# A change to a kernel

A Trainium2 kernel in raw Bass. Each change is traced through the code before it is run; then its result is given, and at the end why.

## The inputs

The reference program's inputs, by name, type and shape:

~~~text
x: float32 [6250, 64]
src: int32 [200000]
dst: int32 [200000]
edge_attr_64: float32 [200000, 64]
edge_weight1: float32 [200000, 1]
L0_gnn_Wa: float32 [64, 64]
L0_gnn_att_w: float32 [128, 1]
L0_gnn_Wg: float32 [64, 64]
L0_gnn_gate_w: float32 [192, 1]
L1_gnn_eng: float32 [64]
L1_gnn_enb: float32 [64]
L1_gnn_eW1: float32 [64, 256]
L1_gnn_eb1: float32 [256]
L1_gnn_eW2: float32 [256, 64]
L1_gnn_eb2: float32 [64]
L1_gnn_Wq: float32 [3, 64, 64]
L1_gnn_bq: float32 [3, 64]
L1_gnn_Wkn: float32 [3, 64, 64]
L1_gnn_bkn: float32 [3, 64]
L1_gnn_Wke: float32 [3, 64, 64]
L1_gnn_bke: float32 [3, 64]
L1_gnn_Wvn: float32 [3, 64, 64]
L1_gnn_bvn: float32 [3, 64]
L1_gnn_Wve: float32 [3, 64, 64]
L1_gnn_bve: float32 [3, 64]
L1_gnn_Wself: float32 [3, 64, 64]
L1_gnn_bself: float32 [3, 64]
L1_gnn_Wih: float32 [3, 64, 64]
L1_gnn_bih: float32 [3, 64]
L1_gnn_Whh: float32 [3, 64, 64]
L1_gnn_bhh: float32 [3, 64]
L1_gnn_Wout: float32 [3, 64, 64]
L1_gnn_bout: float32 [3, 64]
L1_gnn_n1g: float32 [3, 64]
L1_gnn_n1b: float32 [3, 64]
L1_gnn_n2g: float32 [3, 64]
L1_gnn_n2b: float32 [3, 64]
L1_gnn_mW1: float32 [3, 64, 256]
L1_gnn_mb1: float32 [3, 256]
L1_gnn_mW2: float32 [3, 256, 64]
L1_gnn_mb2: float32 [3, 64]
L1_gnn_ng: float32 [64]
L1_gnn_nb: float32 [64]
~~~

## The kernel

This version passes the check below. Parts that the changes do not touch are left out, as marked.

~~~python
import concourse.bass as bass
from concourse import mybir
from contextlib import ExitStack
P = 128
N = 6250
E = 200000
D = 64
H = 8
HD = D // H
L = 3
HID = 4 * D
C = 56
NCH = 28
T = C * NCH
EP = P * T
NT = 49
NPR = (NT + 1) // 2
NP = 2 * NPR * P
# ... lines 19 to 23 left out
NB = len(BLK)
PAIRS = C // 2
PT = C // 8
BIG = 1e30
R0 = 3 + 2 * D
# ... lines 29 to 34 stand in the diff
NTW, NLW = 19, 30
A_DVE = 3 * NB
B_PE, B_ACT, B_DVE = 11, 8, 5
HALVES = (range(0, 3), range(3, NB))
PD_RP, PD_END = 8, 9
# ... lines 40 to 43 left out
def build(nc, A, out):
    f32, bf16, i32 = mybir.dt.float32, mybir.dt.bfloat16, mybir.dt.int32
    ALU, ACT, AX = mybir.AluOpType, mybir.ActivationFunctionType, mybir.AxisListType
# ... lines 47 to 54 left out
    qexp = dram("qexp", (EP + NP, D))
    st0 = dram("st0", (EP + 1 + P, R0))
    st1 = dram("st1", (EP + 1 + P, R1))
# ... lines 58 to 62 left out
    def chunk_rows(t, width, c):
        return t[0:EP, :].rearrange("(p t) w -> p (t w)", p=P)[:, bass.ds(c * (C * width), C * width)]
    src_pt = A["src"].rearrange("(p t) -> p t", p=P)
    ew_pt = A["edge_weight1"].rearrange("(p t) o -> p (t o)", p=P)
    with ctx:
        def sbx(stack):
            return lambda name, shape, dt=f32: stack.enter_context(nc.sbuf_tensor(name, shape, dt))
        def sem(name):
            return ctx.enter_context(nc.semaphore(name))
        sb = sbx(ctx)
        ident = sb("ident", [P, P])
        onesD = sb("onesD", [P, P])
        cont = sb("cont", [P, T])
        srcI = sb("srcI", [P, 2, C], i32)
        firstI = sb("firstI", [P, 1], i32)
        endI = sb("endI", [P, NT], i32)
        startI = sb("startI", [P, NT], i32)
        fixI = sb("fixI", [P, 1], i32)
# ... lines 81 to 86 stand in the diff
        MX = sb("MX", [P, V1])
        MXT = sb("MXT", [V1, P])
        MT = sb("MT", [V1, P])
        VT = sb("VT", [V1, P])
        sh = sb("sh", [V1, 2, P])
# ... lines 92 to 94 left out
        wide = sb("wide", [P, 2, V1])
        rfix = sb("rfix", [P, R0])
        wfix = sb("wfix", [P, R0])
        Wkvp = sb("Wkvp", [P, 4 * D])
# ... lines 99 to 107 left out
        PS = ctx.enter_context(nc.psum_tensor("PS", [P, 8, 512], f32))
# ... lines 109 to 118 left out
        waits_sp, waits_pool, waits_pe = sem("waits_sp"), sem("waits_pool"), sem("waits_pe")
# ... lines 120 to 133 left out
        st0_out = [sem(f"st0_out{u}") for u in range(2)]
# ... lines 135 to 139 left out
        u_x, u_dve, u_act, u_pe, u_out = (sem(n) for n in ("u_x", "u_dve", "u_act", "u_pe", "u_out"))
        l_w = sem("l_w")
        l_t = sem("l_t")
        a_x, a_pe, a_dve, a_act, h_out = (sem(n) for n in ("a_x", "a_pe", "a_dve", "a_act", "h_out"))
# ... lines 144 to 150 stand in the diff
        done1 = sem("done1")
        kv_ready = sem("kv_ready")
# ... lines 153 to 159 stand in the diff
        first = ExitStack()
        sb = sbx(first)
        Wcat = sb("Wcat", [D, 132])
        Wa_s = sb("Wa_s", [D, D])
# ... lines 164 to 198 left out
        OHW = NT + P
# ... lines 200 to 235 left out
        rows0 = G0f[:, 0:NT * R0].rearrange("p (t w) -> p t w", t=NT)
# ... lines 237 to 239 left out
        tq0 = S0f[:, (2 * NPR + NT) * D:(2 * NPR + 2 * NT) * D].rearrange("p (t d) -> p t d", t=NT)
        n49 = [S0f[:, 2 * (NPR + NT) * D + NT * k:2 * (NPR + NT) * D + NT * (k + 1)] for k in range(8)]
        xT0 = G0f[:, NT * R0:NT * R0 + NW]
        first.close()
# ... lines 244 to 271 stand in the diff
        block = ctx.enter_context(nc.Block())
        @block.sync
        def _(sp):
            loads = ((dstI[:, :], A["dst"].rearrange("(p t) -> p t", p=P)),
# ... lines 276 to 278 left out
                     (gw2r[:, :], A["gate_w"][D:2 * D, :].rearrange("d o -> o d").broadcast_to([P, D])),
                     (W1raw[0:D, :], A["eW1"]), (W1raw[D:P, :], A["eW1"]),
                     (engc[0:D, :], A["eng"].unsqueeze(1)), (engc[D:P, :], A["eng"].unsqueeze(1)),
                     (enbc[:, :], A["enb"].unsqueeze(1)),
# ... lines 283 to 288 left out
            def load_features(g):
                sp.dma_start(xg[:, :, :], A["x"][bass.ds(g * GN, GN), :].rearrange("(t p) d -> p t d", p=P)).then_inc(n0_x, 16)
            load_features(0)
            def col(l, j, name, s):
                for q in range(2):
                    sp.dma_start(cb[q * D:(q + 1) * D, j:j + 1], A[name][bass.ds(l, 1), :].rearrange("o d -> d o"),
                                 allow_slow_non_contiguous=True).then_inc(s, 16)
            def mat(l, dst, name, s, rows=slice(0, D)):
                sp.dma_start(dst, A[name][bass.ds(l, 1), rows, :].rearrange("o a b -> (o a) b")).then_inc(s, 16)
            def table_weights(l):
                for j, name in ((N1G, "n1g"), (N1B, "n1b")):
                    col(l, j, name, l_t)
                for q in range(2):
# ... lines 302 to 309 stand in the diff
            sp.dma_start(s2exp[0:EP, :].rearrange("(p k t) o -> p k (t o)", p=P, k=4),
# ... lines 311 to 319 stand in the diff
            def store_tables(g):
                sp.wait_ge(n0_act, 4 * g + 4)
                sp.dma_start(tab0[bass.ds(g * GN, GN), :].rearrange("(t p) w -> p t w", p=P), tg[:, :, 0:W0]).then_inc(n0_tab, 16)
            with sp.Fori(0, NG - 1) as g:
# ... lines 324 to 327 left out
                sp.sem_inc(n0_free, 1)
# ... lines 329 to 337 left out
            def loads(c, u, index):
                if index:
                    sp.wait_ge(seen0, c + 1)
                    sp.dma_start(srcI[:, u, :], src_pt[:, bass.ds(c * C, C)]).then_inc(idx0[u], 16)
                sp.wait_ge(xe_free, c + 1)
                sp.dma_start(xe[:, u, :, :].rearrange("p c d -> p (c d)"), chunk_rows(A["edge_attr_64"], D, c)).then_inc(xe_in[u], 16)
                sp.wait_ge(done0, c + 1)
                sp.dma_start(ewC[:, u, :], ew_pt[:, bass.ds(c * C, C)]).then_inc(in0[u], 16)
                sp.dma_start(s2C[:, u, :], chunk_rows(s2exp, 1, c)).then_inc(in0[u], 16)
                sp.dma_start(chunk_rows(qexp, D, c).rearrange("p (k n) -> p k n", k=8),
                             zeros[:, :].unsqueeze(1).broadcast_to([P, 8, C * D // 8])).then_inc(zq, 16)
# ... lines 349 to 354 left out
            for u in range(2):
                sp.wait_ge(st0_out[u], 16 * (NCH // 2 + 1))
# ... lines 357 to 360 left out
            sp.wait_ge(zq, 16 * NCH)
            sp.wait_ge(ea_out, 16 * (NCH + 1))
            sp.dma_start(nX, x1Td[:, :]).then_inc(a_x, 16)
            sp.wait_ge(a_x, 16)
            with sp.Fori(0, L) as l:
# ... lines 366 to 368 left out
                for q in range(2):
                    rows = slice(q * D, (q + 1) * D)
# ... lines 371 to 379 left out
                for k in range(NB):
                    hold(sp, waits_sp, a_dve, l * A_DVE + 2 * NB + k + 1)
# ... lines 382 to 386 left out
                hold(sp, waits_sp, q_put, (l + 1) * (16 * NT))
                hold(sp, waits_sp, q_first, (l + 1) * 16)
                sp.dma_start(qexp[0:EP, :].rearrange("(p t) d -> p t d", p=P)[:, 0, :], qb[:, :]).then_inc(q_done, 16)
                hold(sp, waits_sp, q_done, (l + 1) * 16)
                hold(sp, waits_sp, h_out, (l + 1) * 32)
                for k in range(2):
                    hold(sp, waits_sp, a_out[k], (l + 1) * (16 * ((NB + 1 - k) // 2)))
                with sp.Fori(0, NCH // 2) as i:
                    for u in range(2):
# ... lines 396 to 405 stand in the diff
                table_weights(l + 1)
                hold(sp, waits_sp, b_dve, (l + 1) * (B_DVE * NB) + 1)
            for q in range(2):
                for j, name in ((NGC, "ng"), (NBC, "nb")):
                    sp.dma_start(cb[q * D:(q + 1) * D, j:j + 1], A[name].unsqueeze(1), allow_slow_non_contiguous=True).then_inc(c_x, 16)
# ... lines 411 to 418 left out
        def _(pool):
# ... lines 420 to 425 left out
            for first, w in ((0, NT), (NT, P)):
                last = nc.gpsimd.iota(rep[:, first * C:(first + w) * C].rearrange("p (w c) -> p w c", c=C),
                                      [[1, w], [0, C]], base=0, channel_multiplier=0, **exact)
            last.then_inc(pool_c, 1)
# ... lines 430 to 443 left out
            nc.gpsimd.indirect_dma_start(out=rfix[:, 0:W0], out_offset=None, in_=tab0[:, :],
                                         in_offset=IND(ap=firstI[:, 0:1], axis=0)).then_inc(s2_first, 16)
            pool.wait_ge(p_dve, 6)
            pool.wait_ge(idx0[1], 16)
            gathers(1, G0, tab0, lambda t: got0[1])
            with pool.Fori(1, NCH // 2) as i:
                for u in range(2):
# ... lines 451 to 459 stand in the diff
                nc.gpsimd.indirect_dma_start(out=st[:, :], out_offset=IND(ap=fixI[:, 0:1], axis=0),
                                             in_=wfix[:, 0:R], in_offset=None).then_inc(f_put, 16)
                hold(pool, waits_pool, f_put, o * 16 + 16)
# ... lines 463 to 469 stand in the diff
                        hold(pool, waits_pool, a_dve, l * A_DVE + 2 * NB + j // 8 + 1)
                    nc.gpsimd.indirect_dma_start(out=qexp[:, :], out_offset=IND(ap=startI[:, j:j + 1], axis=0),
                                                 in_=q_all[:, j, :], in_offset=None).then_inc(q_put, 16)
                hold(pool, waits_pool, q_dram, l * 16 + 16)
                nc.gpsimd.indirect_dma_start(out=qb[:, :], out_offset=None, in_=tabq[:, :],
                                             in_offset=IND(ap=firstI[:, 0:1], axis=0)).then_inc(q_first, 16)
                for k in range(2):
                    hold(pool, waits_pool, a_out[k], (l + 1) * (16 * ((NB + 1 - k) // 2)))
                hold(pool, waits_pool, h_out, (l + 1) * 32)
                with pool.Fori(0, NCH // 2) as i:
                    for u in range(2):
                        c = 2 * i + u
# ... lines 482 to 488 stand in the diff
            pe.wait_ge(w_in, 16 * NWIN)
            pe.wait_ge(p_dve, 2)
            tr(PS[0:D, 6, 0:D], Wa_s[:, :], ident[0:D, 0:D])
            mm(PS[:, 7, 0:1], W1raw[0:D, 0:P], enbc[:, :], start=True, stop=True)
            mm(PS[:, 7, 1:2], W1raw[0:D, P:2 * P], enbc[:, :], start=True, stop=True).then_inc(p_pe, 1)
            pe.wait_ge(p_dve, 4)
            mm(PS[0:D, 6, 64:66], WaT[:, :], attc[:, :], start=True, stop=True).then_inc(p_pe, 1)
            pe.wait_ge(p_dve, 5)
            zb = zw[:, :].bitcast(bf16)
            mm(PS[0:NT, 7, 0:P], zb[:, 0:NT], zb[:, 0:P], start=True, stop=False, skip_group_check=True)
            def degrees(c, u):
                pe.wait_ge(oh_ready, 2 * c + 2)
                for t in range(C):
                    last = mm(PS[0:NT, 7, 0:P], oh[u][:, t, 0:NT], oh[u][:, t, NT:OHW], start=False, stop=False,
                              skip_group_check=True)
                last.then_inc(oh_used, 1)
            pe.sem_inc(n0_free, 1)
            with pe.Fori(0, NG) as g:
                hold(pe, waits_pe, n0_x, 16 * g + 16)
                for j in range(TG):
                    last = tr(PSf[0:D, 2048 + j * P:2048 + (j + 1) * P], xg[:, j, :], ident[:, :])
                last.then_inc(n0_pe, 1)
                degrees(2 * g, 0)
                pe.wait_ge(n0_act, 4 * g + 1)
                for j in range(TG):
                    last = mm(PSf[:, j * 256:j * 256 + 132], xTg[0:D, j * P:(j + 1) * P], Wcat[:, :], start=True, stop=True)
                last.then_inc(n0_pe, 1)
# ... lines 516 to 519 left out
            mm(PS[0:NT, 7, 0:P], zb[:, 0:NT], zb[:, 0:P], start=False, stop=True, skip_group_check=True).then_inc(p_pe, 1)
            pe.wait_ge(n0_act, 4 * NG)
            pe.wait_ge(p_dve, 6)
            mm(PS[0:NT, 1, 0:1], tri[0:NT, 0:NT], cumR[0:NT, P - 1:P], start=True, stop=True).then_inc(p_pe, 1)
# ... lines 524 to 527 left out
            tr(PS[0:V1, 5, 0:P], F2b[:, :], ident[:, :]).then_inc(p_pe, 1)
            pe.wait_ge(p_dve, PD_END)
            def turn(u, s):
                for j in range(4):
                    t = 8 * s + 2 * j
                    last = tr(PS[:, 0, j * P:(j + 1) * P], xe[:, u, t:t + 2, :].rearrange("p a d -> p (a d)"), ident[:, :])
                last.then_inc(m_pe, 1)
            with pe.Fori(0, NCH // 2) as i:
                for u in range(2):
# ... lines 537 to 539 left out
                    for s in range(PT):
                        pe.wait_ge(m_act, 42 * c + (1 if s == 0 else 6 * s))
                        for r in range(2):
                            for kh in range(2):
                                last = mm(PS[:, 1 + 2 * r + kh, :], W1p[:, r, kh, :], xT8[:, :], start=True, stop=True)
                            last.then_inc(m_pe, 1)
                        if s < PT - 1:
                            turn(u, s + 1)
                        for r in range(2):
                            pe.wait_ge(m_act, 42 * c + 6 * s + 3 + 2 * r)
                            for kh in range(2):
                                last = mm(PS[:, 5, :], W2p[:, kh, r, :], hid8[:, r, kh, :],
                                          start=(r == 0 and kh == 0), stop=(r == 1 and kh == 1))
                        last.then_inc(m_pe, 1)
            def fix(V, o, maxes, fm):
                pe.wait_ge(f_dve, o * 5 + 1)
                if fm is not None:
                    tr(PS[0:D, 2, 0:P], fm, ident[:, :])
                tr(PS[0:V, 0, 0:P], MX[:, 0:V], ident[:, :])
                tr(PS[0:V, 1, 0:P], maxes, ident[:, :]).then_inc(f_pe, 1)
                pe.wait_ge(f_dve, o * 5 + 3)
                if fm is not None:
                    tr(PS[:, 5, 0:D], FMT[:, 1, :], ident[0:D, 0:D])
                tr(PS[:, 3, 0:V], sh[0:V, 0, :], ident[0:V, 0:V])
                tr(PS[:, 4, 0:V], sh[0:V, 1, :], ident[0:V, 0:V]).then_inc(f_pe, 1)
            fix(V0, 0, S0[:, 1, C, 1:1 + V0], S0[:, 1, C, 1 + V0:R0])
            for k in range(NB):
                c0, w = BLK[k]
                pe.wait_ge(u_dve, NB + 2 + k)
                for j in range(w // P):
                    m = c0 // P + j
                    last = tr(PS[:, k, j * P:(j + 1) * P], xn0p[:, m * P:(m + 1) * P], ident[:, :])
                last.then_inc(u_pe, 1)
            def per_block(step, done, sem_, base, first):
                for k in range(NB):
                    hold(pe, waits_pe, sem_, base + first + k + 1)
# ... lines 576 to 579 left out
            with pe.Fori(0, L) as l:
                hold(pe, waits_pe, l_t, (l + 1) * (16 * NTW))
                hold(pe, waits_pe, b_dve, l * (B_DVE * NB) + 1)
# ... lines 583 to 585 left out
                for k in range(NB):
                    c0, w = BLK[k]
                    hold(pe, waits_pe, a_dve, l * A_DVE + NB + k + 1)
                    if k == 0:
                        hold(pe, waits_pe, a_act, (l + 1) * (2 * NB))
                    if k >= 2:
                        hold(pe, waits_pe, a_dve, l * A_DVE + 2 * NB + k - 1)
                    for j in range(w // P):
                        last = mm(PS[:, 4 * (k % 2) + j, 0:6 * D], nH[:, c0 + j * P:c0 + (j + 1) * P], Wqkv[:, :], start=True, stop=True)
                    last.then_inc(a_pe, 1)
                with pe.Fori(0, NCH // 2) as i:
                    for u in range(2):
                        n = l * NCH + 2 * i + u
                        pe.wait_ge(ea_in[u], l * (NCH // 2 * 16) + i * 16 + 16)
                        for s in range(PT):
# ... lines 601 to 618 stand in the diff
                    for j in range(w // P):
                        last = tr(PS[:, k, j * P:(j + 1) * P], nag[:, c0 + j * P:c0 + (j + 1) * P], ident[:, :])
                    return last
                def gates(k, c0, w):
                    mm(PS[:, k, 0:w], Wn[:, 1, :], nB2[:, c0:c0 + w], start=True, stop=False)
                    return mm(PS[:, k, 0:w], Wn[:, 2, :], nH[:, c0:c0 + w], start=False, stop=True)
                def product(i, src):
                    return lambda k, c0, w: mm(PS[:, k, 0:w], Wn[:, i, :], src[:, c0:c0 + w], start=True, stop=True)
                def hidden(kh, q):
                    return lambda k, c0, w: mm(PS[:, k, 0:w], mW1s[:, q, kh * P:(kh + 1) * P], nB5[:, c0:c0 + w], start=True, stop=True)
                def folded(k, c0, w):
                    for n, src in enumerate(HIDDEN):
                        last = mm(PS[:, k, 0:w], mW2s[:, n // 2, n % 2, :], src[:, c0:c0 + w], start=(n == 0), stop=(n == 3))
                    return last
                A_ = l * (B_ACT * NB)
                def on(half, step, sem_, base, steps, awaited):
                    for k in half:
                        hold(pe, waits_pe, sem_, base + after(steps, awaited, k))
                        step(k, *BLK[k]).then_inc(b_pe, 1)
                for half in HALVES:
                    for k in half:
                        hold(pe, waits_pe, sums_ready, l * NB + k + 1)
                        turned(k, *BLK[k]).then_inc(b_pe, 1)
                    if half is HALVES[0]:
                        hold(pe, waits_pe, b_x, l * 32 + 32)
# ... lines 644 to 655 left out
            def tail(step, sem_, first):
                for k in range(NB):
                    pe.wait_ge(sem_, first + k + 1)
                    step(k, *BLK[k]).then_inc(c_pe, 1)
            def back(k, c0, w):
                for j in range(w // P):
                    last = tr(PS[:, k, j * P:(j + 1) * P], nB5[:, c0 + j * P:c0 + (j + 1) * P], ident[:, :])
# ... lines 663 to 668 left out
        def _(act):
            f = nc.scalar.activation
            with act.Fori(0, NG) as g:
                act.wait_ge(n0_pe, 2 * g + 1)
                f(xTg[0:D, :], PSf[0:D, 2048:2048 + GN], ACT.Copy).then_inc(n0_act, 1)
# ... lines 674 to 676 left out
                f(tg[:, :, :], w[:, 0:TG, 0:132], ACT.Copy).then_inc(n0_act, 1)
                f(s2n[:, bass.ds(g * TG, TG)], w[:, 0:TG, 130], ACT.Copy).then_inc(n0_act, 1)
# ... lines 679 to 693 left out
            def edges(c, u, ahead):
                features(c, 1)
                for s in range(PT):
# ... lines 697 to 706 left out
                    act.wait_ge(m_pe, 28 * c + (4 * s + 5 if s < PT - 1 else 28))
                    f(eaC[:, 4 * s:4 * s + 4, :].rearrange("p a b -> p (a b)"), PS[:, 5, :], ACT.Identity,
                      bias=b2c[:, 0:1]).then_inc(m_act, 1)
                    if s == PT - 3:
                        act.wait_ge(done0, c + 3)
                        act.dma_start(chunk_rows(st0, R0, c), S0[:, u, 1:C + 1, :].rearrange("p c w -> p (c w)")).then_inc(st0_out[u], 16)
# ... lines 713 to 716 left out
                act.sem_inc(xe_free, 1)
# ... lines 718 to 727 left out
            def fix(V, o, scale):
                act.wait_ge(f_dve, o * 5 + 2)
                f(abE[0:V, :, :], ab[0:V, :, :], ACT.Exp, scale=scale).then_inc(f_act, 1)
                act.wait_ge(f_dve, o * 5 + 4)
                f(abE[:, :, 0:V], ab[:, :, 0:V], ACT.Exp, scale=scale).then_inc(f_act, 1)
# ... lines 733 to 738 left out
            f(n49[0], n49[7], ACT.Sqrt, bias=epsc[:, 0:1], scale=1.0 / D).then_inc(u_act, 1)
            for k in range(NB):
                c0, w = BLK[k]
                act.wait_ge(u_pe, k + 1)
                f(xT0[:, c0:c0 + w], PS[:, k, 0:w], ACT.Copy).then_inc(u_act, 1)
            def per_block(step, done, sem_, base, first):
                for k in range(NB):
                    act.wait_ge(sem_, base + first + k + 1)
# ... lines 747 to 749 left out
            def inverse_root(done, sem_, value, norm, blocks=range(NB)):
# ... lines 751 to 754 left out
                for k in blocks:
                    c0, w = BLK[k]
                    act.wait_ge(ln_ready, norm * NB + k + 1)
                    f(nB4[:, c0:c0 + w], nB4[:, c0:c0 + w], ACT.Exp, scale=-0.5).then_inc(done, 1)
# ... lines 759 to 775 stand in the diff
                    for k in half:
                        act.wait_ge(sem_, base + after(steps, awaited, k))
                        step(k, *BLK[k]).then_inc(b_act, 1)
                for half in HALVES:
                    on(half, lambda k, c0, w: f(nB2[:, c0:c0 + w], PS[:, k, 0:w], ACT.Copy), b_pe, P_, B_PE, 0)
# ... lines 781 to 790 left out
        def _(dve):
            v = nc.vector
            tt, ts, stt, cp, red = v.tensor_tensor, v.tensor_scalar, v.scalar_tensor_tensor, v.tensor_copy, v.tensor_reduce
            scan = v.tensor_tensor_scan
            settle = dve.drain
            def along(ap, shape):
                return ap.unsqueeze(len(shape) - 1).broadcast_to(shape)
            dve.sem_inc(oh_used, 2)
# ... lines 799 to 814 left out
            ts(tri[:, :], iotaR[:, :], iotaC[:, 0:1], None, ALU.is_gt).then_inc(p_dve, 1)
# ... lines 816 to 826 left out
            for r in range(2):
                rows = slice(r * D, (r + 1) * D)
# ... lines 829 to 901 left out
            with dve.Fori(0, NCH // 2) as i:
                for u in range(2):
                    c = 2 * i + u
                    X = xe[:, u, :, :]
                    S, Sb = S0[:, u, :, :], S0[:, 1 - u, :, :]
                    G = G0[:, u, :, :]
# ... lines 908 to 935 left out
                    tt(dd0[:, 0, :], dd0[:, 0, :], S[:, 1:C + 1, 0], ALU.subtract).then_inc(d0_ready, 1)
                    tt(G[:, :, D:2 * D], G[:, :, D:2 * D], along(ewC[:, u, :], [P, C, D]), ALU.mult)
                    dve.wait_ge(sq_ready, c + 1)
                    red(rs8[:, :], sq, AX.X, ALU.add).then_inc(var_ready, 1)
# ... lines 940 to 942 left out
                    tt(X, X, along(rs8[:, :], [P, C, D]), ALU.mult).then_inc(xn_ready, 1)
# ... lines 944 to 950 left out
                    for k in range(D):
                        last = scan(S[:, 1:C + 1, 2 + k], ee0[:, 0, :], G[:, :, k], S[:, 0, 2 + k:3 + k], ALU.mult, ALU.add)
                    settle().then_inc(done0, 1)
            def fix(V, o, state, spread, copied, fm):
                spread()
                settle().then_inc(f_dve, 1)
                dve.wait_ge(f_pe, o * 2 + 1)
                cp(MXT[0:V, :], PS[0:V, 0, 0:P])
                cp(VT[0:V, :], PS[0:V, 1, 0:P])
                if fm:
                    cp(FMT[:, 0, :], PS[0:D, 2, 0:P])
                settle()
                scan(MT[0:V, :], gmask[0:V, :], MXT[0:V, :], -BIG, ALU.add, ALU.max)
                if fm:
                    v.memset(FMT[:, 1, 0:1], -BIG)
                    settle()
                    scan(FMT[:, 1, 1:P], gmask[0:D, 0:P - 1], FMT[:, 0, 0:P - 1], -BIG, ALU.add, ALU.max)
                settle()
                tt(ab[0:V, 0, 1:P], MT[0:V, 0:P - 1], gmask[0:V, 1:P], ALU.add)
                v.memset(ab[0:V, 0, 0:1], -BIG)
                tt(ab[0:V, 1, :], MXT[0:V, :], MT[0:V, :], ALU.subtract)
                settle()
                tt(ab[0:V, 0, 1:P], ab[0:V, 0, 1:P], MT[0:V, 1:P], ALU.subtract).then_inc(f_dve, 1)
                dve.wait_ge(f_act, o * 2 + 1)
                tt(VT[0:V, :], VT[0:V, :], abE[0:V, 1, :], ALU.mult)
                v.memset(sh[0:V, 0, 0:1], -BIG)
                v.memset(sh[0:V, 1, 0:1], 0.0)
                cp(sh[0:V, 0, 1:P], MT[0:V, 0:P - 1])
                settle()
                scan(sh[0:V, 1, 1:P], abE[0:V, 0, 0:P - 1], VT[0:V, 0:P - 1], 0.0, ALU.mult, ALU.add)
                settle().then_inc(f_dve, 1)
                dve.wait_ge(f_pe, o * 2 + 2)
                dve.wait_ge(f_got, o * 16 + 16)
                copied()
                settle()
                tt(wide[:, 0, 0:V], MX[:, 0:V], PS[:, 3, 0:V], ALU.max)
                cp(wide[:, 1, 0:V], PS[:, 4, 0:V])
                settle()
                tt(ab[:, 0, 0:V], PS[:, 3, 0:V], wide[:, 0, 0:V], ALU.subtract)
                tt(ab[:, 1, 0:V], MX[:, 0:V], wide[:, 0, 0:V], ALU.subtract)
# ... lines 991 to 1000 stand in the diff
                tt(wfix[:, first:first + V], wfix[:, first:first + V], wide[:, 1, 0:V], ALU.add)
                settle().then_inc(f_dve, 1)
            def spread0(row):
# ... lines 1004 to 1010 stand in the diff
            for k in range(NB):
                at = slice(8 * k, min(8 * k + 8, NT))
                n = at.stop - at.start
                dve.wait_ge(rows_got[k], 16 * n)
                ts(n49[0][:, at], rows0[:, at, 1], 1e-30, None, ALU.max)
                tt(tp0[:, at, :], rows0[:, at, 3 + D:R0], gw2r[:, :].unsqueeze(1).broadcast_to([P, n, D]), ALU.mult)
                settle()
                v.reciprocal(n49[1][:, at], n49[0][:, at])
                red(n49[6][:, at], tp0[:, at, :], AX.X, ALU.add)
                tt(n49[3][:, at], rows0[:, at, 2 + D], n49[2][:, at], ALU.mult)
# ... lines 1021 to 1037 left out
                tt(xn0[:, at, :], xn0[:, at, :], along(n49[6][:, at], [P, n, D]), ALU.subtract)
                settle()
                tt(tp0[:, at, :], xn0[:, at, :], xn0[:, at, :], ALU.mult)
                settle()
                last = red(n49[7][:, at], tp0[:, at, :], AX.X, ALU.add)
            last.then_inc(u_dve, 1)
            dve.wait_ge(u_act, NB + 1)
            v.reciprocal(n49[1], n49[0])
            settle()
            for k in range(NB):
                at = slice(8 * k, min(8 * k + 8, NT))
# ... lines 1049 to 1061 stand in the diff
                    dve.wait_ge(sem_, base + first + k + 1)
                    step(k, *BLK[k]).then_inc(done, 1)
            def centre(src):
                return lambda k, c0, w: tt(nB5[:, c0:c0 + w], src[:, c0:c0 + w], PS[:, k, 0:w], ALU.subtract)
            def normed(dst, g_, b_):
                def step(k, c0, w):
                    out_ = tt(nB5[:, c0:c0 + w], nB5[:, c0:c0 + w], nB4[:, c0:c0 + w], ALU.mult)
                    if g_ is not None:
                        settle()
                        out_ = ts(dst[:, c0:c0 + w], nB5[:, c0:c0 + w], cb[:, g_:g_ + 1], cb[:, b_:b_ + 1], ALU.mult, ALU.add)
# ... lines 1072 to 1074 left out
            with dve.Fori(0, L) as l:
                dve.wait_ge(l_t, (l + 1) * (16 * NTW))
# ... lines 1077 to 1082 left out
                for k in range(NB):
# ... lines 1084 to 1087 left out
                    s_ = PS[:, 4 * (k % 2):4 * (k % 2) + w // P, 0:6 * D].rearrange("p j (q w) -> p j q w", q=2)
                    kv_ = nkv[k % 2][:, 0:2 * w].rearrange("p (j q w) -> p j q w", q=2, w=2 * D)
                    q_ = q_all[:, 2 * c0 // P:2 * (c0 + w) // P, :].rearrange("p (j q) d -> p j q d", q=2)
                    for q in range(2):
                        tt(kv_[:, :, q, :], s_[:, :, q, D:3 * D],
# ... lines 1093 to 1146 stand in the diff
                def sums(half):
                    for k in half:
# ... lines 1149 to 1160 stand in the diff
                    stt(nB4[:, c0:c0 + w], PS[:, k, 0:w], cb[:, BSELF:BSELF + 1], nB2[:, c0:c0 + w], ALU.add, ALU.subtract)
                    settle()
                    tt(nB4[:, c0:c0 + w], nB4[:, c0:c0 + w], nB3[:, c0:c0 + w], ALU.mult)
                    settle()
# ... lines 1165 to 1201 left out
def kernel(**inputs):
# ... lines 1203 to 1207 left out
    rows = {'x': (NP, 0), 'src': (EP, 0), 'dst': (EP, N), 'edge_attr_64': (EP, 0), 'edge_weight1': (EP, 0)}
# ... lines 1209 to 1224 left out
~~~

## The check

Each version is built for the chip and then run in the instruction-level simulator with its race detector on. The run must end, and the outputs must be finite and agree with the reference within bounds. A version can fail by a data race, a semaphore race, a deadlock, NaN or inf, wrong values, a read of memory that it has not written, or a refusal by the build. The simulator fills memory that was never written with NaN and refuses most reads of bytes that still belong to an earlier tile. The race detector takes semaphore waits and drains, with what follows from them, as order. Queue order serves between TensorE's matmuls and transposes, except in the row-tile case below; on another engine it does not order a compute instruction's write after an earlier compute instruction's read, whatever the distance. It also counts as data races, when nothing orders them, two engines on one PSUM bank and 32-partition quadrant, reads included; two matmuls from different row tiles of one tiling mode into one bank and quadrant; and two Pool instructions in which different Q7 cores both read or both write the same 16 partitions, the cores being counted from each operand's start partition. A wait on an engine's compute instruction covers its earlier compute instructions. Most reads of SBUF or PSUM bytes last written under another tensor's name are refused, padding included.

## Change 1, to the kernel above

~~~diff
--- before.py
+++ after.py
@@ -29,6 +29,8 @@
 V0 = 2 + D
 R1 = 2 * H + D
 V1 = H + D
+CX = C + 1
+HV = HD + 1
 W0 = 2 * D + 3
 SCALE = float(HD) ** -0.5
 NWIN = 18
@@ -81,6 +83,7 @@
         gmask = sb("gmask", [V1, P])
         contC = sb("contC", [P, C])
         maskC = sb("maskC", [P, C])
+        lastc = sb("lastc", [P, R1])
         zeros = sb("zeros", [P, C * D // 8])
         iotaFX = sb("iotaFX", [P, 1])
         epsc = sb("epsc", [P, 1])
@@ -144,7 +147,8 @@
         a_out = [sem(f"a_out{k}") for k in range(2)]
         q_dram, q_put, q_first, q_done = (sem(n) for n in ("q_dram", "q_put", "q_first", "q_done"))
         idx1 = [sem(f"idx1_{u}") for u in range(2)]
-        q_in = [sem(f"q_in{u}") for u in range(2)]
+        q_in = sem("q_in")
+        q_flat = sem("q_flat")
         ea_in = [sem(f"ea_in{u}") for u in range(2)]
         got1 = [[sem(f"got1_{u}_{k}") for k in range(PT)] for u in range(2)]
         seen1 = sem("seen1")
@@ -153,7 +157,9 @@
         k_used = sem("k_used")
         v_moved = sem("v_moved")
         d1_ready, e1_ready = sem("d1_ready"), sem("e1_ready")
-        st1_out = [sem(f"st1_out{u}") for u in range(2)]
+        st1_out = sem("st1_out")
+        st1_pad = sem("st1_pad")
+        s_rows = sem("s_rows")
         sums_ready = sem("sums_ready")
         b_x, b_pe, b_dve, b_act, b_out = (sem(n) for n in ("b_x", "b_pe", "b_dve", "b_act", "b_out"))
         c_x, c_pe, c_dve, c_act, c_out = (sem(n) for n in ("c_x", "c_pe", "c_dve", "c_act", "c_out"))
@@ -244,28 +250,36 @@
         second = ExitStack()
         sb = sbx(second)
         G1 = sb("G1", [P, 2, C, 2 * D])
-        Q1 = sb("Q1", [P, 2, C, D])
-        PR = sb("PR", [P, C, D])
-        S1 = sb("S1", [P, 2, C + 1, R1])
+        QQ = sb("QQ", [P, C * D + D * CX])
+        PX = sb("PX", [P, V1 * CX])
+        SX = sb("SX", [P, R1, CX])
+        S1 = sb("S1", [P, C, R1])
         EA = sb("EA", [P, 2, PAIRS, P])
-        al1 = sb("al1", [P, C, H])
-        dd1 = sb("dd1", [P, 2, C, H])
-        ee1 = sb("ee1", [P, 2, C, H])
+        al1 = sb("al1", [P, H, CX])
+        dd1 = sb("dd1", [P, 2, H, CX])
+        mask8 = sb("mask8", [P, H, CX])
         qb = sb("qb", [P, D])
-        ql = sb("ql", [P, D])
-        qlb = sb("qlb", [P, D])
         G1f = G1[:, :, :, :].rearrange("p u c w -> p (u c w)")
         EAf = EA[:, :, :, :].rearrange("p u a b -> p (u a b)")
         nX, nH, nB2, nB3 = (G1f[:, k * NW:(k + 1) * NW] for k in range(4))
         nB4, nB5 = (EAf[:, k * NW:(k + 1) * NW] for k in range(2))
-        Q1f = Q1[:, :, :, :].rearrange("p u c w -> p (u c w)")
-        PRf = PR[:, :, :].rearrange("p c w -> p (c w)")
+        Q1f, PRf = QQ[:, :], PX[:, :]
+        Q1 = QQ[:, 0:C * D].rearrange("p (c d) -> p c d", d=D)
+        Qf = QQ[:, C * D:].rearrange("p (d x) -> p d x", x=CX)
+        PR = PX[:, 0:C * D].rearrange("p (c d) -> p c d", d=D)
+        SXf = SX[:, :, :].rearrange("p r x -> p (r x)")
+        cont8 = PS[:, 6, 0:H * CX].rearrange("p (h x) -> p h x", x=CX)
+        ee1 = PS[:, 7, 0:H * C].rearrange("p (h t) -> p h t", t=C)
         q_all = PRf[:, 0:2 * NPR * D].rearrange("p (t d) -> p t d", d=D)
         nag = PRf[:, 0:2 * NPR * D]
         rows1 = Q1f[:, 0:NT * R1].rearrange("p (t w) -> p t w", t=NT)
         rden = Q1f[:, 4000:4000 + NT * H].rearrange("p (t h) -> p t h", t=NT)
         HIDDEN = (nH, nB2, nB3, nB4)
         nkv = [Q1f[:, 4608 + 1024 * k:4608 + 1024 * (k + 1)] for k in range(2)]
+        def kv_of(b):
+            return PS[:, b:b + 2, :].rearrange("p k (t w) -> p (k t) w", w=2 * D)
+        def sums_of(x):
+            return x[:, H:R1, :].rearrange("p (h j) x -> p h j x", j=HV)
         def hold(eng, passed, s, value):
             eng.wait_ge(s, value)
             eng.sem_inc(passed, 1)
@@ -302,8 +316,8 @@
                     rows = slice(q * D, (q + 1) * D)
                     for j, name in enumerate(("Wq", "Wkn", "Wvn")):
                         mat(l, Wqkv[rows, (3 * q + j) * D:(3 * q + j + 1) * D], name, l_t)
-                    mat(l, Wkvp[rows, q * D:(q + 1) * D], "Wke", l_t)
-                    mat(l, Wkvp[rows, (2 + q) * D:(3 + q) * D], "Wve", l_t)
+                    for j, name in enumerate(("Wke", "Wve")):
+                        mat(l, Wkvp[rows, (2 * q + j) * D:(2 * q + j + 1) * D], name, l_t)
                 for j, name in enumerate(("bq", "bkn", "bvn", "bke", "bve")):
                     sp.dma_start(bqkv[:, j, :], A[name][bass.ds(l, 1), :].broadcast_to([P, D])).then_inc(l_t, 16)
             sp.wait_ge(p_dve, 1)
@@ -311,9 +325,9 @@
                          zeros[:, 0:T // 4].unsqueeze(1).broadcast_to([P, 4, T // 4])).then_inc(p_z, 16)
             sp.dma_start(st0[EP:EP + 1, :], zeros[0:1, 0:R0]).then_inc(st0_out[0], 16)
             sp.dma_start(st0[EP + 1:EP + 1 + P, :], zeros[:, 0:R0]).then_inc(st0_out[1], 16)
-            sp.dma_start(st1[EP:EP + 1, :], zeros[0:1, 0:R1]).then_inc(st1_out[0], 16)
+            sp.dma_start(st1[EP:EP + 1, :], zeros[0:1, 0:R1]).then_inc(st1_pad, 16)
             sp.dma_start(st1[EP + 1:EP + 2, :], zeros[0:1, 0:R1]).then_inc(ea_out, 16)
-            sp.dma_start(st1[EP + 2:EP + 1 + P, :], zeros[0:P - 1, 0:R1]).then_inc(st1_out[1], 16)
+            sp.dma_start(st1[EP + 2:EP + 1 + P, :], zeros[0:P - 1, 0:R1]).then_inc(st1_pad, 16)
             for u in range(2):
                 sp.dma_start(srcI[:, u, :], src_pt[:, u * C:(u + 1) * C]).then_inc(idx0[u], 16)
             table_weights(0)
@@ -396,10 +410,11 @@
                         c = 2 * i + u
                         sp.wait_ge(seen1, l * NCH + c + 1)
                         sp.dma_start(srcI[:, u, :], src_pt[:, bass.ds(c * C, C)]).then_inc(idx1[u], 16)
+                        sp.wait_ge(q_flat, l * NCH + c + 1)
+                        sp.dma_start(QQ[:, 0:C * D], chunk_rows(qexp, D, c)).then_inc(q_in, 16)
                         sp.wait_ge(done1, l * NCH + c + 1)
                         sp.dma_start(EA[:, u, :, :].rearrange("p a b -> p (a b)"),
                                      eaT[bass.ds(c, 1), :, :].rearrange("o p n -> (o p) n")).then_inc(ea_in[u], 16)
-                        sp.dma_start(Q1[:, u, :, :].rearrange("p c d -> p (c d)"), chunk_rows(qexp, D, c)).then_inc(q_in[u], 16)
                 hold(sp, waits_sp, f_dve, l * 5 + 10)
                 sp.dma_start(nH, hTd[:, :]).then_inc(b_x, 16)
                 sp.dma_start(nX, xTd[:, :]).then_inc(b_x, 16)
@@ -451,9 +466,9 @@
                     pool.wait_ge(idx0[u], 16 * i + 16)
                     hold(pool, waits_pool, done0, 2 * i + u + 1)
                     gathers(u, G0, tab0, lambda t: got0[u])
-            def fix_and_fetch(st, R, o, outs, stored, rows):
-                for u in range(2):
-                    hold(pool, waits_pool, outs[u], stored)
+            def fix_and_fetch(st, R, o, outs, rows):
+                for out_, stored in outs:
+                    hold(pool, waits_pool, out_, stored)
                 nc.gpsimd.indirect_dma_start(out=rfix[:, 0:R], out_offset=None, in_=st[:, :],
                                              in_offset=IND(ap=fixI[:, 0:1], axis=0)).then_inc(f_got, 16)
                 hold(pool, waits_pool, f_dve, o * 5 + 5)
@@ -463,7 +478,8 @@
                 for j in range(NT):
                     nc.gpsimd.indirect_dma_start(out=rows[:, j, :], out_offset=None, in_=st[:, :],
                                                  in_offset=IND(ap=endI[:, j:j + 1], axis=0)).then_inc(rows_got[j // 8], 16)
-            fix_and_fetch(st0, R0, 0, st0_out, 16 * (NCH // 2 + 1), rows0)
+            fix_and_fetch(st0, R0, 0, [(st0_out[u], 16 * (NCH // 2 + 1)) for u in range(2)], rows0)
+            pool.wait_ge(st1_pad, 32)
             with pool.Fori(0, L) as l:
                 for j in range(NT):
                     if j % 8 == 0:
@@ -482,7 +498,7 @@
                         pool.wait_ge(idx1[u], l * (NCH // 2 * 16) + i * 16 + 16)
                         hold(pool, waits_pool, done1, l * NCH + c + 1)
                         gathers(u, G1, tabkv, lambda t: got1[u][t // 8])
-                fix_and_fetch(st1, R1, l + 1, st1_out, l * (NCH // 2 * 16) + 16 * (NCH // 2 + 1), rows1)
+                fix_and_fetch(st1, R1, l + 1, [(st1_out, (l + 1) * (16 * NCH) + 16)], rows1)
         @block.tensor
         def _(pe):
             mm, tr = nc.tensor.matmul, nc.tensor.transpose
@@ -601,18 +617,17 @@
                             pe.wait_ge(got1[u][s], l * (NCH // 2 * 128) + i * 128 + 128)
                             if s == PT - 1:
                                 pe.sem_inc(seen1, 1)
-                            b = 2 * (s % 4)
-                            pe.wait_ge(k_used, n * PT + s + (2 if s < 3 else 1))
-                            pe.wait_ge(v_moved, n * PT + s + (2 if s < 3 else 1))
+                            b = 2 * ((u * PT + s) % 3)
+                            free = 2 if u == 0 and s < 2 else 1
+                            pe.wait_ge(v_moved, n * PT + s + free)
                             for k in range(2):
-                                mm(PS[:, b + k, :], ident[:, :], G1[:, u, 8 * s:8 * s + 8, k * D:(k + 1) * D],
+                                mm(PS[:, b + k, :], ident[:, :], G1[:, u, 8 * s + 4 * k:8 * s + 4 * k + 4, :],
                                    start=True, stop=False, skip_group_check=True)
                             for j in range(4):
-                                for k in range(2):
-                                    last = mm(PS[:, b + k, P * j:P * j + P], EA[:, u, 4 * s + j, :], Wkvp[:, k * P:(k + 1) * P],
-                                              start=False, stop=True, skip_group_check=True)
+                                last = mm(PS[:, b + j // 2, 2 * P * (j % 2):2 * P * (j % 2) + 2 * P], EA[:, u, 4 * s + j, :], Wkvp[:, :],
+                                          start=False, stop=True, skip_group_check=True)
                             last.then_inc(kv_ready, 1)
-                fix(V1, l + 1, S1[:, 1, C, H:R1], None)
+                fix(V1, l + 1, lastc[:, H:R1], None)
                 hold(pe, waits_pe, l_w, (l + 1) * (16 * NLW))
                 B = l * (B_DVE * NB) + 1
                 def turned(k, c0, w):
@@ -759,17 +774,34 @@
             with act.Fori(0, L) as l:
                 per_block(square, a_act, a_dve, l * A_DVE, 0)
                 inverse_root(a_act, a_pe, lambda k: l * (3 * NB) + NB + k + 1, 2 * l)
-                with act.Fori(0, NCH // 2) as i:
-                    for u in range(2):
-                        n = l * NCH + 2 * i + u
-                        for s in range(PT):
-                            b = 2 * (s % 4)
-                            act.wait_ge(kv_ready, n * PT + s + 1)
-                            f(G1[:, u, 8 * s:8 * s + 8, D:2 * D], PS[:, b + 1, :].rearrange("p (t d) -> p t d", t=8), ACT.Copy).then_inc(v_moved, 1)
-                        act.wait_ge(d1_ready, n + 1)
-                        f(ee1[:, :, :, :], dd1[:, :, :, :], ACT.Exp, scale=SCALE).then_inc(e1_ready, 1)
-                        act.wait_ge(done1, n + 3)
-                        act.dma_start(chunk_rows(st1, R1, 2 * i + u), S1[:, u, 1:C + 1, :].rearrange("p c w -> p (c w)")).then_inc(st1_out[u], 16)
+                def query(n):
+                    act.wait_ge(q_in, n * 16 + 16)
+                    act.wait_ge(k_used, n * PT + 3)
+                    f(Qf[:, :, 1:CX], Q1.rearrange("p c d -> p d c"), ACT.Copy).then_inc(q_flat, 1)
+                def edges1(c, u, ahead):
+                    n = l * NCH + c
+                    for s in range(PT):
+                        b = 2 * ((u * PT + s) % 3)
+                        act.wait_ge(k_used, n * PT + s + 4)
+                        f(G1[:, u, 8 * s:8 * s + 8, D:2 * D], kv_of(b)[:, :, D:2 * D], ACT.Copy).then_inc(v_moved, 1)
+                    if ahead:
+                        query(n + 1)
+                    act.wait_ge(d1_ready, n + 1)
+                    f(ee1, dd1[:, 1, :, 1:CX], ACT.Exp, scale=SCALE).then_inc(e1_ready, 1)
+                    f(sums_of(SX)[:, :, HD, 1:CX], dd1[:, 1, :, 1:CX], ACT.Exp, scale=SCALE).then_inc(e1_ready, 1)
+                    f(PX[:, :].rearrange("p (h j x) -> p h j x", h=H, j=HV),
+                      dd1[:, 0, :, :].unsqueeze(2).broadcast_to([P, H, HV, CX]), ACT.Exp, scale=SCALE).then_inc(e1_ready, 1)
+                    act.wait_ge(done1, n + 3)
+                    act.wait_ge(st1_out, n * 16 + 16)
+                    f(S1[:, :, :], SX[:, :, 1:CX].rearrange("p r c -> p c r"), ACT.Copy).then_inc(s_rows, 1)
+                    act.wait_ge(s_rows, n + 2)
+                    act.dma_start(chunk_rows(st1, R1, c), S1[:, :, :].rearrange("p c w -> p (c w)")).then_inc(st1_out, 16)
+                query(l * NCH)
+                with act.Fori(0, NCH // 2 - 1) as i:
+                    edges1(2 * i, 0, True)
+                    edges1(2 * i + 1, 1, True)
+                edges1(NCH - 2, 0, True)
+                edges1(NCH - 1, 1, False)
                 fix(V1, l + 1, SCALE)
                 P_ = l * (B_PE * NB)
                 def on(half, step, sem_, base, steps, awaited):
@@ -991,10 +1023,10 @@
                 settle().then_inc(f_dve, 1)
                 dve.wait_ge(f_act, o * 2 + 2)
                 return
-            def join(V, first, nmax, R, fm):
+            def join(V, first, maxes, R, fm):
                 tt(wide[:, 1, 0:V], wide[:, 1, 0:V], abE[:, 0, 0:V], ALU.mult)
                 tt(wfix[:, first:first + V], rfix[:, first:first + V], abE[:, 1, 0:V], ALU.mult)
-                cp(wfix[:, 0:nmax], wide[:, 0, 0:nmax])
+                cp(wfix[:, 0:first], maxes)
                 if fm:
                     tt(wfix[:, R - D:R], rfix[:, R - D:R], PS[:, 5, 0:D], ALU.max)
                 settle()
@@ -1004,7 +1036,7 @@
                 cp(MX[:, 0:V0 - 1], row[:, 0:1].broadcast_to([P, V0 - 1]))
                 v.memset(MX[:, V0 - 1:V0], 0.0)
             fix(V0, 0, None, lambda: spread0(S0[:, 1, C, :]), lambda: spread0(rfix), True)
-            join(V0, 1, 1, R0, True)
+            join(V0, 1, wide[:, 0, 0:1], R0, True)
             ts(n49[3], degn[:, :], 1.0, None, ALU.max)
             settle()
             v.reciprocal(n49[2], n49[3])
@@ -1049,13 +1081,17 @@
                 tt(xn0[:, at, :], xn0[:, at, :], along(n49[1][:, at], [P, at.stop - at.start, D]), ALU.mult).then_inc(u_dve, 1)
             dve.wait_ge(u_out, 16)
             dve.wait_ge(ea_out, 16 * (NCH + 1))
-            v.memset(S1[:, 1, C, :], 0.0)
-            v.memset(qlb[:, :], 0.0)
+            v.memset(SX[:, :, C:CX], 0.0)
+            v.memset(Qf[:, :, 0:1], 0.0)
+            v.memset(dd1[:, 0, :, 0:1], -BIG)
             settle()
             dve.sem_inc(done1, 2)
             dve.sem_inc(seen1, 2)
-            dve.sem_inc(k_used, 4)
-            dve.sem_inc(v_moved, 4)
+            dve.sem_inc(k_used, 3)
+            dve.sem_inc(v_moved, 3)
+            dve.sem_inc(q_flat, 1)
+            dve.sem_inc(s_rows, 1)
+            dve.sem_inc(st1_out, 16)
             dve.sem_inc(b_dve, 1)
             def per_block(step, done, sem_, base, first):
                 for k in range(NB):
@@ -1093,54 +1129,51 @@
                            bkv[:, :, :].rearrange("p a d -> p (a d)").unsqueeze(1).broadcast_to([P, w // P, 2 * D]), ALU.add)
                         tt(q_[:, :, q, :], s_[:, :, q, 0:D], bqkv[:, 0, :].unsqueeze(1).broadcast_to([P, w // P, D]), ALU.add)
                     settle().then_inc(a_dve, 1)
+                v.memset(cont8[:, :, 0:1], 0.0)
                 with dve.Fori(0, NCH // 2) as i:
                     for u in range(2):
                         c = 2 * i + u
                         n = l * NCH + c
-                        S, Sb = S1[:, u, :, :], S1[:, 1 - u, :, :]
-                        Q, Qb = Q1[:, u, :, :], Q1[:, 1 - u, :, :]
-                        G = G1[:, u, :, :]
-                        cp(contC[:, :], cont[:, bass.ds(c * C, C)])
-                        dve.wait_ge(st1_out[u], l * (16 * (NCH // 2)) + i * 16 + 16)
-                        cp(S[:, 0, :], Sb[:, C, :])
+                        cp(cont8[:, :, 1:CX], cont[:, bass.ds(c * C, C)].unsqueeze(1).broadcast_to([P, H, C]))
+                        cp(al1[:, :, 0:1], SX[:, 0:H, C:CX])
                         settle()
-                        ts(maskC[:, :], contC[:, :], -1.0, BIG, ALU.add, ALU.mult)
-                        dve.wait_ge(q_in[u], l * (16 * (NCH // 2)) + i * 16 + 16)
-                        cp(ql[:, :], qlb[:, :])
+                        ts(mask8[:, :, :], cont8, -1.0, BIG, ALU.add, ALU.mult)
+                        dve.wait_ge(q_flat, n + 2)
+                        for h in range(H):
+                            rows = QQ[:, C * D + h * HD * CX:C * D + (h + 1) * HD * CX]
+                            scan(rows, PS[:, 6, 0:H * CX], rows, 0.0, ALU.mult, ALU.add)
                         settle()
-                        for k in range(D):
-                            scan(Q[:, :, k], contC[:, :], Q[:, :, k], ql[:, k:k + 1], ALU.mult, ALU.add)
+                        cp(Qf[:, :, 0:1], Qf[:, :, C:CX])
+                        for s in range(PT):
+                            b = 2 * ((u * PT + s) % 3)
+                            dve.wait_ge(kv_ready, n * PT + s + 1)
+                            tt(PR[:, 8 * s:8 * s + 8, :], kv_of(b)[:, :, 0:D],
+                               Qf[:, :, 1 + 8 * s:9 + 8 * s].rearrange("p d t -> p t d"), ALU.mult).then_inc(k_used, 1)
                         settle()
-                        cp(qlb[:, :], Q[:, C - 1, :])
-                        for s in range(PT):
-                            b = 2 * (s % 4)
-                            dve.wait_ge(kv_ready, n * PT + s + 1)
-                            tt(PR[:, 8 * s:8 * s + 8, :], PS[:, b, :].rearrange("p (t d) -> p t d", t=8),
-                               Q[:, 8 * s:8 * s + 8, :], ALU.mult).then_inc(k_used, 1)
+                        red(al1[:, :, 1:CX].rearrange("p h t -> p t h"), PR.rearrange("p t (h d) -> p t h d", h=H), AX.X, ALU.add)
+                        dve.wait_ge(s_rows, n + 1)
+                        cp(SX[:, H:R1, 0:1], SX[:, H:R1, C:CX])
                         settle()
-                        red(al1[:, :, :], PR[:, :, :].rearrange("p t (h d) -> p t h d", h=H), AX.X, ALU.add)
+                        scan(SXf[:, 0:H * CX], mask8[:, :, :].rearrange("p h x -> p (h x)"), al1[:, :, :].rearrange("p h x -> p (h x)"),
+                             -BIG, ALU.add, ALU.max)
                         settle()
-                        for h in range(H):
-                            scan(S[:, 1:C + 1, h], maskC[:, :], al1[:, :, h], S[:, 0, h:h + 1], ALU.add, ALU.max)
+                        tt(dd1[:, 0, :, 1:CX], SX[:, 0:H, 0:C], mask8[:, :, 1:CX], ALU.add)
+                        tt(dd1[:, 1, :, 1:CX], al1[:, :, 1:CX], SX[:, 0:H, 1:CX], ALU.subtract)
                         settle()
-                        tt(dd1[:, 0, :, :], S[:, 0:C, 0:H], along(maskC[:, :], [P, C, H]), ALU.add)
-                        tt(dd1[:, 1, :, :], al1[:, :, :], S[:, 1:C + 1, 0:H], ALU.subtract)
+                        tt(dd1[:, 0, :, 1:CX], dd1[:, 0, :, 1:CX], SX[:, 0:H, 1:CX], ALU.subtract).then_inc(d1_ready, 1)
+                        dve.wait_ge(e1_ready, 3 * n + 1)
+                        tt(sums_of(SX)[:, :, 0:HD, 1:CX], G1[:, u, :, D:2 * D].rearrange("p t (h d) -> p h d t", h=H),
+                           ee1.unsqueeze(2).broadcast_to([P, H, HD, C]), ALU.mult)
                         settle()
-                        tt(dd1[:, 0, :, :], dd1[:, 0, :, :], S[:, 1:C + 1, 0:H], ALU.subtract).then_inc(d1_ready, 1)
-                        dve.wait_ge(e1_ready, n + 1)
-                        vals = G[:, :, D:2 * D].rearrange("p t (h d) -> p t h d", h=H)
-                        tt(vals, vals, along(ee1[:, 1, :, :], [P, C, H, HD]), ALU.mult)
-                        for h in range(H):
-                            scan(S[:, 1:C + 1, H + h], ee1[:, 0, :, h], ee1[:, 1, :, h], S[:, 0, H + h:H + h + 1], ALU.mult, ALU.add)
-                        settle()
-                        for k in range(D):
-                            scan(S[:, 1:C + 1, 2 * H + k], ee1[:, 0, :, k // HD], G[:, :, D + k], S[:, 0, 2 * H + k:2 * H + k + 1], ALU.mult, ALU.add)
+                        dve.wait_ge(e1_ready, 3 * n + 3)
+                        scan(SXf[:, H * CX:], PX[:, :], SXf[:, H * CX:], 0.0, ALU.mult, ALU.add)
                         settle().then_inc(done1, 1)
+                cp(lastc[:, :], SX[:, :, C])
+                settle()
                 def spread1(row):
-                    cp(MX[:, 0:H], row[:, 0:H])
-                    cp(MX[:, H:V1].rearrange("p (h d) -> p h d", h=H), along(row[:, 0:H], [P, H, HD]))
-                fix(V1, l + 1, None, lambda: spread1(S1[:, 1, C, :]), lambda: spread1(rfix), False)
-                join(V1, H, H, R1, False)
+                    cp(MX[:, 0:V1].rearrange("p (h j) -> p h j", h=H), along(row[:, 0:H], [P, H, HV]))
+                fix(V1, l + 1, None, lambda: spread1(lastc), lambda: spread1(rfix), False)
+                join(V1, H, wide[:, 0, 0:V1].rearrange("p (h j) -> p h j", h=H)[:, :, 0], R1, False)
                 dve.wait_ge(l_w, (l + 1) * (16 * NLW))
                 tt(bgc[:, :], cb[:, BIH:BIH + 1], cb[:, BHH:BHH + 1], ALU.add)
                 v.memset(nag[:, NT * D:], 0.0)
@@ -1149,12 +1182,13 @@
                         c0, w = BLK[k]
                         t0, t1 = 2 * c0 // P, min(2 * (c0 + w) // P, NT)
                         dve.wait_ge(rows_got[k], (l + 2) * (16 * (t1 - t0)))
-                        ts(rden[:, t0:t1, :], rows1[:, t0:t1, H:2 * H], 1e-16, None, ALU.add)
+                        won = rows1[:, t0:t1, H:R1].rearrange("p t (h j) -> p t h j", j=HV)
+                        ts(rden[:, t0:t1, :], won[:, :, :, HD], 1e-16, None, ALU.add)
                         settle()
                         v.reciprocal(rden[:, t0:t1, :], rden[:, t0:t1, :])
                         settle()
                         tt(nag[:, t0 * D:t1 * D].rearrange("p (t h d) -> p t h d", h=H, d=HD),
-                           rows1[:, t0:t1, 2 * H:R1].rearrange("p t (h d) -> p t h d", h=H),
+                           won[:, :, :, 0:HD],
                            rden[:, t0:t1, :].unsqueeze(3).broadcast_to([P, t1 - t0, H, HD]), ALU.mult)
                         settle().then_inc(sums_ready, 1)
                 def mix(k, c0, w):
~~~

### Trace

1. Hunks in order.
 - Constants: CX=57, HV=9; `lastc` [P,80] is added.
 - Semaphores: `q_in`, `st1_out` become single; `q_flat`, `st1_pad`, `s_rows` are new.
 - Second stack: QQ, PX, SX, S1, al1, dd1, mask8 reshaped; `cont8` in PSUM bank 6, `ee1` in bank 7.
 - SP: Wkvp column order, pad stores, the q load moved behind `q_flat`.
 - Pool: the outs list and a `st1_pad` wait.
 - PE: three bank pairs (0-5), K|V interleaved; `fix` takes `lastc`.
 - ACT: `query`, `edges1`, three exps, transpose into S1, store.
 - DVE: `join`, seeds, flat scans, `spread1`, new row layout `won`.

2. Space. New second stack in floats: 14336+7232+4104+4560+4480+7168+456+912+456+64 = 43768. Old: 14336+7168+3584+9120+7168+448+896+896+192 = 43808. With `lastc` in the outer stack the net is 40 floats (160 B); the first stack meets 320 B more. The whole total lies in left-out lines.

3. PSUM extents. cont8 is 8*57=456 fp32 and ee1 8*56=448, each within a 512-fp32 bank. PE's edge matmuls use b in {0,2,4}, hence banks 0-5. Does the QKV phase still use 6 and 7? Those banks belong to odd blocks, which DVE itself reads before `settle().then_inc(a_dve, 1)`, and the memset of `cont8[:, :, 0:1]` comes after. ACT reaches bank 7 only after `d1_ready`. The bank pair of `fix` is 0-5. No shared bank here.

4. Is a bank pair rewritten too early? With g=7n+s, slots run 0,1,2,... over 14 groups and restart. Usually the previous user is g-3; v_moved is seeded 3, so `free=1` asks 3+(g-2)=g+1: groups through g-3 moved. At the restart g=14 reuses the slot of g=12 and g=15 that of 13, distance 2; `free = 2 if u == 0 and s < 2` asks for g-2. g=16 reuses 11, which 1 covers. At g=0,1 the waits are 2 and 3, met by the seed. ACT's copy waits k_used ≥ g+4, which is seed 3 plus DVE's product g, so v_moved also says that DVE has read the pair. ACT's removed `kv_ready` wait follows through DVE's own wait.

5. Weights. Row half q goes to columns (2q+j)*64, so edge q of a pair gets K|V at 128q. Pair 4s+j writes bank b+j//2 at 256*(j%2), matching G1 rows 8s+2j and 8s+2j+1. The identity matmul with `start=True` covers all 512 columns first. Off-diagonal zeros rest on a left-out initialisation of Wkvp.

6. Query path. SP for c=0 waits q_flat ≥ 1 (seed), loads QQ[0:3584]; ACT waits q_in ≥ 16 and copies into Qf columns 1-56, q_flat becomes 2; DVE waits n+2=2. For n=1 SP waits 2, so the load does not overwrite unread q. `query(n+1)` waits k_used ≥ 7(n+1)+3, all products of chunk n, and by queue position the carry `cp(Qf[:, :, 0:1], Qf[:, :, C:CX])` too. Last chunk: `edges1(NCH - 1, 1, False)` makes no query, so 28 per layer, and layer l starts at 28l+1. Can ACT's first increment come before the q_flat seed? No: q_in needs the SP load, which needs that seed.

7. Could the early query deadlock? The SP load for n+1 needs SP past `done1 ≥ n+1` (chunk n-2 done), seen1 ≥ n+2 (chunk n-1 seen) and query n finished. None needs chunk n's exps, so it proceeds.

8. Flat scans. Column 0 of cont8 is 0, so 0*state+carry restarts each row. mask8 column 0 is -1e30, so max(state-1e30, carry) gives the carry, all finite (lowest -2e30). For sums, dd1[:,0,:,0] is -BIG, so PX is 0 there and the state becomes SX column 0. One h covers 8 rows × 57 = 456, the length of cont8; sums cover 72*57=4104, the size of PX. At layer starts the carries are leftovers; Qf column 0 may hold nkv or rows1 values, of the same tensor QQ and finite. The replaced code also kept S and qlb from layer to layer, with no reset, so a zero cont at each partition's first edge is implied; its setup is left out.

9. SX and S1. DVE writes SX after `s_rows ≥ n+1`: seed 1 plus n transposes. ACT transposes after done1 ≥ n+3 (seed 2), and after st1_out ≥ 16n+16, so S1's earlier store has landed. Its own `s_rows ≥ n+2` wait precedes the DMA. ACT's later exp into SX after its own read: d1_ready(n+1) follows DVE's s_rows wait, which orders it. ACT's exp writes index HD while DVE's product writes 0:HD; disjoint bytes. The scan then waits 3n+3.

10. PX aliases PR. ACT fills PX after d1_ready, which follows the settled reduction; DVE's next PR write follows the scan's settle and its wait for 3n+3. dd1 and ee1 are rewritten under the same waits. V in G1: e1_ready ≥ 3n+1 covers ACT's earlier V copies.

11. Semaphore seeds. st1_out: DVE adds 16, and the first store is issued only after a wait for 16; one DMA is in flight. Pool waits 448(l+1)+16, the exact total. st1_pad ends at 32 and Pool waits 32. The v_moved and s_rows increments of ACT need DVE increments made after the seeds.

12. Operands. VectorE may take one PSUM tensor input, as the Trainium skill's PSUM page states: the products, mask, q scans and `ee1` product each take one. PSUM writes are fp32. Patterns have at most three free dimensions. The two banks that a read spans are contiguous in kv_of.

13. Fix and tail. lastc is copied, settled, then spread with nine repeats per head (72 columns). `join` takes every ninth maximum into wfix[:,0:8]; for V0 it is one column as before. `won[..., HD]` is the denominator, 0:HD the values. rows1 (3920), rden (4000-4392) and nkv (to 6656) fit QQ's 7232; nag's 3200 fits PX. PE reaches banks 0-5 after f_dve, itself after all ACT copies.

14. No fault is found. The riskiest new access is the bank pair reuse at the chunk-pair restart, closed by `free = 2 if u == 0 and s < 2 else 1`. Residual doubt is in left-out lines: Wkvp's zeroing, the SBUF total, cont's first column. The forecast is a pass.

Verdict before the run: it passes the check (chance of passing: 80 in 100).

### Result

The version passed the check. It also gave the right result on a Trainium2 chip.

## Why change 1 passed

A near version failed with a data race:

~~~text
PsumBankConflict: PSUM bank conflict (core 0): Activation READ(PS) and the earlier DVE READ(PS) both use PSUM bank 0, partitions 0-31, and nothing orders them: the earlier instruction is DVE instruction #4559 and engine Activation is only synchronized with DVE instructions through #4545.
Prior Instruction I-6030 : DVE TensorTensor wait:S[kv_ready]>=R[DVE_tmp_6027] out=[dt.float32@PX_set:[[4104, 128], [1, 512]]] in=[dt.float32@PS_set:[[4096, 128], [128, 8], [1, 64]], dt.float32@QQ_set+3585:[[7232, 128], [1, 8], [57, 64]]] op=AluOpType.mult  update:S[k_used]++1
[cut]
~~~

From that version to this one:

~~~diff
--- before.py
+++ after.py
@@ -499,5 +499,5 @@
                         hold(pool, waits_pool, done1, l * NCH + c + 1)
                         gathers(u, G1, tabkv, lambda t: got1[u][t // 8])
-                fix_and_fetch(st1, R1, l + 1, [(st1_out, (l + 1) * (16 * NCH))], rows1)
+                fix_and_fetch(st1, R1, l + 1, [(st1_out, (l + 1) * (16 * NCH) + 16)], rows1)
         @block.tensor
         def _(pe):
@@ -620,5 +620,4 @@
                             b = 2 * ((u * PT + s) % 3)
                             free = 2 if u == 0 and s < 2 else 1
-                            pe.wait_ge(k_used, n * PT + s + free)
                             pe.wait_ge(v_moved, n * PT + s + free)
                             for k in range(2):
@@ -784,5 +783,5 @@
                     for s in range(PT):
                         b = 2 * ((u * PT + s) % 3)
-                        act.wait_ge(kv_ready, n * PT + s + 1)
+                        act.wait_ge(k_used, n * PT + s + 4)
                         f(G1[:, u, 8 * s:8 * s + 8, D:2 * D], kv_of(b)[:, :, D:2 * D], ACT.Copy).then_inc(v_moved, 1)
                     if ahead:
~~~

The tightest place is two engines reading one bank pair. Before the change the K matmuls went to bank `b`, read only by DVE, and the V matmuls to `b + 1`, read only by ACT. Now each bank holds K and V of four edges, so DVE's product (`kv_of(b)[:, :, 0:D]`) and ACT's copy (`kv_of(b)[:, :, D:2 * D]`) both read both banks.

The line that holds is `act.wait_ge(k_used, n * PT + s + 4)`. k_used is seeded with 3, and the product of group g = 7n+s brings it to g+4, so the copy starts only after that product.

The near version had `act.wait_ge(kv_ready, n * PT + s + 1)` there, and DVE waits for the same kv_ready value. The two reads were then free to overlap. The message names them: Activation READ and DVE READ of bank 0, the DVE one being I-6030, which increments k_used. Its QQ offset 3585 = 3584+1 and bank 0 fit u=0, s=0.

With that order, v_moved also implies that DVE has read the pair, so the PE wait on k_used could go.

The deciding rule, that reads by two engines in one bank and quadrant collide, is in the message and also in the Trainium skill's PSUM page, which measured wrong data on trn2.

The trace in hindsight. Step 4 decided it: seed 3 plus product g gives g+4, so "v_moved also says that DVE has read the pair". It used this for PE's rewriting of the pair and never named ACT and DVE reading one bank together. Step 3 checked only banks 6 and 7 for sharing, so its "No shared bank here" does not cover banks 0-5, which DVE and ACT both read. Step 14 named pair reuse as the riskiest access, while the near version broke on the ACT wait that step 4 put in words.

Recounted: slots with distance 2 at g=14 and 15, 43768 against 43808 floats, and 448(l+1)+16.

Steps 2, 5 and 8 rested on left-out lines. The pass settles for this check the space, the zero blocks of Wkvp and the first column of cont.

To carry over. When a change lays two engines' operands side by side in PSUM banks that each engine formerly had to itself, check that one engine's read waits on the other's read, and not merely on the shared producer.
